# A change to a kernel

A Trainium2 kernel in raw Bass for eight cores. Each change is traced through the code before it is run; then its result is given, and at the end why.

## The inputs

From the reference program:

~~~python
kernel_name = 'mk_sandwich_d1_jaxref_2048_5f0d7f'
def setup_inputs(seed: int = 0):
    np.random.seed(seed)
    _w = jnp.asarray
    def _L0_attn_setup():
        import jax, jax.numpy as jnp
        import numpy as np
        import math
        D = 256
        N = 2048
        B = 8
        N_PLUS_1 = 2048
        key = jax.random.key(seed)
        k1, k2, k3, k4, k5 = jax.random.split(key, 5)
        scale = 1.0 / math.sqrt(D)
        return {'Z_in': jax.random.normal(k1, (B, D + 1, N), dtype=jnp.float32), 'A_l': jax.random.normal(k2, (D, D), dtype=jnp.float32) * scale, 'r_l': jax.random.normal(k3, (1,), dtype=jnp.float32), 'B_l': jax.random.normal(k4, (D, D), dtype=jnp.float32) * scale, 'C_l': jax.random.normal(k5, (D, D), dtype=jnp.float32) * scale}
    _L0_attn_in = _L0_attn_setup()
    def _L0_ffn_setup():
        import jax, jax.numpy as jnp
        import numpy as np
        HIDDEN = 2048
        INTER = 5632
        B, S = (2, 2048)
        def _ternary(key, shape):
            return jax.random.randint(key, shape, -1, 2).astype(jnp.float32)
        key = jax.random.key(seed)
        ks = jax.random.split(key, 7)
        x = jax.random.normal(ks[0], (B, S, HIDDEN), dtype=jnp.float32)
        gate_w = _ternary(ks[1], (INTER, HIDDEN))
        up_w = _ternary(ks[2], (INTER, HIDDEN))
        down_w = _ternary(ks[3], (HIDDEN, INTER))
        gate_s = jax.random.uniform(ks[4], (INTER,), minval=0.01, maxval=0.1, dtype=jnp.float32)
        up_s = jax.random.uniform(ks[5], (INTER,), minval=0.01, maxval=0.1, dtype=jnp.float32)
        down_s = jax.random.uniform(ks[6], (HIDDEN,), minval=0.01, maxval=0.1, dtype=jnp.float32)
        return {'x': x, 'gate_w': gate_w, 'up_w': up_w, 'down_w': down_w, 'gate_s': gate_s, 'up_s': up_s, 'down_s': down_s}
    _L0_ffn_in = _L0_ffn_setup()
    _d = {
        "L0_attn_Z_in": _L0_attn_in["Z_in"],
        "L0_attn_A_l": _L0_attn_in["A_l"],
        "L0_attn_r_l": _L0_attn_in["r_l"],
        "L0_attn_B_l": _L0_attn_in["B_l"],
        "L0_attn_C_l": _L0_attn_in["C_l"],
        "L0_ffn_gate_w": _L0_ffn_in["gate_w"],
        "L0_ffn_up_w": _L0_ffn_in["up_w"],
        "L0_ffn_down_w": _L0_ffn_in["down_w"],
        "L0_ffn_gate_s": _L0_ffn_in["gate_s"],
        "L0_ffn_up_s": _L0_ffn_in["up_s"],
        "L0_ffn_down_s": _L0_ffn_in["down_s"],
    }
    _x0 = _d["L0_attn_Z_in"]
    _d["L0_attn_Z_in"] = jax.random.normal(jax.random.fold_in(jax.random.key(seed), 1), (4, 2048, 2048), dtype=_x0.dtype)
    del _x0
    return _d
~~~

## The kernel

This version passes the check below. Parts that the changes do not touch are left out, as marked.

~~~python
from contextlib import ExitStack
import numpy as np
import ml_dtypes
import concourse.bass as bass
import concourse.mybir as mybir
from concourse.bass_utils import run_bass_kernel_spmd
F32 = mybir.dt.float32
BF16 = mybir.dt.bfloat16
AF = mybir.ActivationFunctionType
ALU = mybir.AluOpType
AX = mybir.AxisListType
P = 128
D = 2048
R = 1024
DT = R // P
NT = D // P
MQ = 512
NQ = D // MQ
J = 256
II = 5632
IT = II // P
HT = D // P
EPS = 1e-5
ORD = [2, 3, 0, 1, 4, 5, 6, 7]
BLKS = [4] * 9 + [8]
BASE = [sum(BLKS[:b]) for b in range(len(BLKS))]
NB = len(BLKS)
WS = 3
HS = 8
DS = 6
NM = IT
A11, A12, A21, A22, S1, S2, S4 = range(7)
S3 = A21
B11, B21, B12, B22, T1, T2, T4 = range(7)
T3 = B12
PROD = {1: (A11, B11), 2: (A12, B21), 3: (S4, B22), 4: (A22, T4),
        5: (S1, T1), 6: (S2, T2), 7: (S3, T3)}
C_RL, C_MK, C_OM, C_LM, C_GS, C_US = 0, 1, 9, 17, 18, 62
C_N = 106
ENGS = ("sync", "gpsimd", "scalar", "vector", "tensor")
OWN = {"scalar": "AC", "vector": "DV", "tensor": "PE"}
class Prog:
    def __init__(self, nc, es):
        self.nc, self.es = nc, es
        self.sems, self.count = {}, {}
        self.lists = {e: [] for e in ENGS}
    def bump(self, name, n):
        if name not in self.sems:
            self.sems[name] = self.es.enter_context(self.nc.semaphore(name))
            self.count[name] = 0
        self.count[name] += n
        return (name, self.count[name])
    def put(self, eng, fn, after=(), sem=None, n=1):
        tok = self.bump(sem, n) if sem else None
        self.lists[eng].append((tuple(after), fn, sem, n))
        return tok
    def pe(self, fn, after=(), sig=True):
        return self.put("tensor", fn, after, "PE" if sig else None)
    def dv(self, fn, after=()):
        return self.put("vector", fn, after, "DV")
    def ac(self, fn, after=()):
        return self.put("scalar", fn, after, "AC")
    def dma(self, eng, sem, out, in_, after=()):
        return self.put(eng, lambda e: e.dma_start(out, in_), after, sem, 16)
    def emit(self):
        with self.nc.Block() as blk:
            for ename in ENGS:
                def body(eng, ename=ename):
                    seen = {}
                    for after, fn, sem, n in self.lists[ename]:
                        for tok in after:
                            if tok is None:
                                continue
                            s, v = tok
                            if v > seen.get(s, 0):
                                eng.wait_ge(self.sems[s], v)
                                seen[s] = v
                        if fn is None:
                            continue
                        ins = fn(eng)
                        if sem is not None:
                            ins.then_inc(self.sems[sem], n)
                blk_fn = {"sync": blk.sync, "gpsimd": blk.gpsimd,
                          "scalar": blk.scalar, "vector": blk.vector,
                          "tensor": blk.tensor}[ename]
                blk_fn(body)
def build_nc():
    nc = bass.Bass("TRN2", target_bir_lowering=False,
                   dynamic_dma_scratch_size=4096)
    t_x = nc.dram_tensor("x", [R, D], F32, kind="ExternalInput")
    t_xtop = nc.dram_tensor("xtop", [J, D], F32, kind="ExternalInput")
    t_bc = nc.dram_tensor("bc", [P, 3, 2, J], F32, kind="ExternalInput")
    t_cpk = nc.dram_tensor("cpk", [P, C_N], F32, kind="ExternalInput")
    t_idm = nc.dram_tensor("idm", [P, 2, P], BF16, kind="ExternalInput")
    t_gu = nc.dram_tensor("gu", [NM, P, 4, R], F32, kind="ExternalInput")
    t_dw = nc.dram_tensor("dw", [II, D], F32, kind="ExternalInput")
    t_ds = nc.dram_tensor("dsr", [P, D], F32, kind="ExternalInput")
    t_y = nc.dram_tensor("y", [R, D], F32, kind="ExternalOutput")
    es = ExitStack()
    pg = Prog(nc, es)
    glob = ExitStack()
    def sb(name, shape, dtype=F32, stack=glob):
        return stack.enter_context(nc.sbuf_tensor(name, shape, dtype))
# ... lines 104 to 136 left out
    lnW = sb("lnW", [P, DT])
    rW = sb("rW", [P, DT])
    bW = sb("bW", [P, DT])
    nmW = sb("nmW", [P, DT])
    wpart = sb("wpart", [P, DT, NQ])
    qpart = sb("qpart", [P, DT, NQ])
    mqW = sb("mqW", [P, DT])
    qlast = sb("qlast", [P, 1])
    def views(size, *groups):
        out = []
        for group in groups:
            with ExitStack() as s:
                out.append([sb(n, sh, dt, s) for n, sh, dt in group])
        sb(f"hold{nc.sbuf_base}", [P, size // 4])
        return out
    ((vp, lc, pc), (stg,), (hdn, tmp, sg)) = views(
        28672,
        [("vp", [P, 2, D], F32), ("lc", [P, 2, D], BF16),
         ("pc", [P, D], BF16)],
        [("stg", [P, 3, 2, J], F32)],
        [("hdn", [P, HS, R], BF16), ("tmp", [P, 4, MQ], F32),
         ("sg", [P, 4, MQ], BF16)])
    ((att,), (acc,)) = views(
        65536, [("att", [P, NT, D], BF16)], [("acc", [P, DT, D], F32)])
    ((bop,), (_, bcb, amixb, gT, Xn, V), (x1r, junk)) = views(
        57344,
        [("bop", [P, 7, 8, MQ], BF16)],
        [("padA", [P, 32768 // 4], F32),
         ("bcb", [P, 2, 2, J], BF16), ("amixb", [P, 2, J], BF16),
         ("gT", [P, 2, J], BF16),
         ("Xn", [P, 2, D], BF16), ("V", [P, 2, D], BF16)],
        [("x1r", [P, 4, D], F32), ("junk", [P, D], BF16)])
    ((_, xT, xr), (wr, dwb), (dwx1, _, dsB, dwx0)) = views(
        67584,
        [("padB", [P, 22528 // 4], F32), ("xT", [P, 3, NT, P], BF16),
         ("xr", [P, 4, D], F32)],
        [("wr", [P, WS, 7, R], BF16), ("dwb", [P, DS, D], BF16)],
        [("dwx1", [P, D], BF16), ("padC", [P, 24576 // 4], F32),
         ("dsB", [P, D], F32), ("dwx0", [P, D], BF16)])
    psum = ExitStack()
    ps = psum.enter_context(nc.psum_tensor("ps", [P, 8, MQ], F32))
    def bank16(b):
        return ps[:, b, :].bitcast(BF16)
    T0B, TRB, LNB = (0, 1, 2, 3), (4, 5), (6, 7)
    tok_bank = {b: () for b in range(8)}
    XCUT = [(0, R), (R, D)]
    xtop_ld = {}
    for k, (lo, hi) in enumerate(XCUT):
        for jt in range(2):
            xtop_ld[(jt, k)] = pg.dma(
                "sync", f"xt{jt}{k}", xr[:, 2 + jt, lo:hi],
                t_xtop.ap()[jt * P:(jt + 1) * P, lo:hi])
    bc_t = pg.dma("gpsimd", "bc", bcb[:, :, :, :], t_bc.ap()[:, 0:2],
                  [xtop_ld[(0, 0)]])
    x_ld, spill, lnf_done, x1_tok = {}, {}, {}, {}
    xslot = [i % 4 for i in range(DT)]
    def load_x(i, after=()):
        dt = ORD[i]
        x_ld[i] = pg.dma("sync", f"xl{xslot[i]}", xr[:, xslot[i], :],
                         t_x.ap()[dt * P:(dt + 1) * P, :], after)
    load_x(0, [xtop_ld[(0, 1)]])
    idm_ld = pg.dma("sync", "idm", idm[:, :, :], t_idm.ap())
    cpk_ld = pg.dma("sync", "cpk", cpk[:, :], t_cpk.ap())
    load_x(1)
    amx_ld = pg.dma("sync", "amx", stg[:, 2, :, :], t_bc.ap()[:, 2])
    eps_t = pg.dv(lambda e: e.memset(eps_c[:, :], EPS))
    pg.ac(lambda e: e.activation(warm[:, :], eps_c[:, :], AF.Ln,
                                 bias=eps_c[:, :]), [eps_t])
    idle_t = pg.dv(lambda e: e.memset(att[:, NT - 1, 0:MQ], 0.0))
    def idle(n, after):
        for k in range(n):
            pg.pe(lambda e: e.matmul(
                ps[:, 3, :], att[:, NT - 1, 0:P], att[:, NT - 1, 0:MQ],
                start=True, stop=True), after if k == 0 else (), sig=False)
    idle(17, [idle_t, xtop_ld[(0, 0)]])
    g_t = []
    for kt in range(2):
        for it in range(2):
# ... lines 215 to 218 left out
        g_t.append(pg.ac(lambda e, kt=kt: e.copy(
            gT[:, kt, :], ps[:, LNB[kt], 0:J]), [t]))
        tok_bank[LNB[kt]] = (g_t[-1],)
    idle(8, [])
    for k, (lo, hi) in enumerate(XCUT):
        for jt in range(2):
            for c in range(lo // MQ, hi // MQ):
                t = pg.dv(lambda e, jt=jt, c=c: e.bn_stats(
                    bnx[:, jt, c, :], xr[:, 2 + jt, c * MQ:(c + 1) * MQ]),
                    [xtop_ld[(jt, k)]])
    for jt in range(2):
# ... lines 230 to 237 left out
    nb = pg.dv(lambda e: e.scalar_tensor_tensor(
        nbx[:, :], mvx[:, 1, 0:1], -1.0, rx[:, 1:2], ALU.mult, ALU.mult),
        [mvx_t, t])
    xn_t = {}
    for q in range(NQ):
        qs = slice(q * MQ, (q + 1) * MQ)
        xn_t[(0, q)] = pg.dv(lambda e, qs=qs: e.tensor_scalar(
            Xn[:, 0, qs], xr[:, 2, qs], mvx[:, 0, 0:1], rx[:, 0:1],
            ALU.subtract, ALU.mult), [t])
        xn_t[(1, q)] = pg.ac(lambda e, qs=qs: e.activation(
            Xn[:, 1, qs], xr[:, 3, qs], AF.Identity, scale=rx[:, 1:2],
            bias=nbx[:, :]), [nb])
    load_x(2, [xn_t[(0, 3)]])
# ... lines 251 to 253 left out
    def stats_chunk(i, c):
        sl = xslot[i]
        st_tok[i] = pg.dv(lambda e: e.bn_stats(
            bn6[:, c, :], xr[:, sl, c * MQ:(c + 1) * MQ]),
            [x_ld[i], st_tok.get(i - 1)])
    def stats_end(i):
        dt = ORD[i]
        t = pg.dv(lambda e: e.bn_aggr(
            mv1[:, dt, :], bn6[:, :, :].rearrange("p a b -> p (a b)")),
            [st_tok[i]])
        st_tok[i] = t
        nm_tok[i] = pg.dv(lambda e: e.tensor_scalar_mul(
            nmu1[:, dt:dt + 1], mv1[:, dt, 0:1], -1.0), [t])
        e1_tok[i] = pg.dv(lambda e: e.tensor_scalar(
            e1[:, dt:dt + 1], mv1[:, dt, 1:2], EPS, EPS, ALU.add, ALU.mult),
            [t])
    def prep_scale(i):
        dt = ORD[i]
        rl = cpk[:, C_RL:C_RL + 1]
        if dt < 2:
# ... lines 274 to 278 left out
            d = pg.dv(lambda e: e.tensor_tensor(
                sS[:, dt:dt + 1], sd1[:, dt:dt + 1],
                cpk[:, C_OM + dt:C_OM + dt + 1], ALU.mult), [a, cpk_ld])
            s_tok[i] = pg.dv(lambda e: e.scalar_tensor_tensor(
                sS[:, dt:dt + 1], cpk[:, C_MK + dt:C_MK + dt + 1], rl,
# ... lines 284 to 288 left out
    def prep_cast(i, half):
        dt, sl = ORD[i], xslot[i]
        hs = slice(half * R, (half + 1) * R)
        cast_tok[(i, half)] = pg.ac(lambda e: e.activation(
            pc[:, hs], xr[:, sl, hs], AF.Identity, bias=nmu1[:, dt:dt + 1]),
            [nm_tok[i], *pc_free])
    def evict(eng, out, in_, after):
        if eng == "scalar":
            return pg.ac(lambda e: e.copy(out, in_), after)
        return pg.dv(lambda e: e.tensor_copy(out, in_), after)
# ... lines 299 to 368 left out
        src = ps[:, bk - 1:bk + 1, :]
# ... lines 370 to 394 left out
    def epi(i, q):
        dt, bk, sl = ORD[i], t0_bank[(i, q)], xslot[i]
        qs = slice(q * MQ, (q + 1) * MQ)
        v_epi[(i, q)] = pg.dv(lambda e: e.scalar_tensor_tensor(
            vp[:, i % 2, qs], ps[:, bk, :], sS[:, dt:dt + 1], xr[:, sl, qs],
            ALU.mult, ALU.add, accum_out=nacc[:, dt, q:q + 1]),
            [t0_tok[(i, q)], s_tok[i], x1_tok.get(i - 2), *amx_t])
        tok_bank[bk] = (v_epi[(i, q)],)
    sq1_t, va_t, ra_t, sqb_t, ltr_t, lnfT_t = {}, {}, {}, {}, {}, {}
    bop_t = {}
    def square1(i, half):
        dt = ORD[i]
        hs = slice(half * R, (half + 1) * R)
        sq1_t[i] = pg.ac(lambda e: e.activation(
            lc[:, i % 2, hs], vp[:, i % 2, hs], AF.Square,
            accum_out=sq1[:, dt, half:half + 1]),
            [v_epi[(i, 2 * half + 1)], ltr_t.get(i - 2), sq1_t.get(i)])
    def norm_a_sum(i):
        dt = ORD[i]
        c = slice(dt, dt + 1)
        a = pg.dv(lambda e: e.reduce_sum(m1s[:, c], nacc[:, dt, :], AX.X),
                  [v_epi[(i, 3)]])
        va_t[i] = pg.dv(lambda e: e.scalar_tensor_tensor(
            va[:, c], m1s[:, c], -1.0 / (D * D), m1s[:, c],
            ALU.mult, ALU.mult), [a])
    def norm_a_var(i):
        dt = ORD[i]
        c = slice(dt, dt + 1)
        b = pg.dv(lambda e: e.reduce_sum(q1s[:, c], sq1[:, dt, :], AX.X),
                  [sq1_t[i]])
        ra_t[i] = pg.dv(lambda e: e.scalar_tensor_tensor(
            va[:, c], q1s[:, c], 1.0 / D, va[:, c], ALU.mult, ALU.add),
            [va_t[i], b])
    def norm_a_dv(i):
        norm_a_sum(i)
        norm_a_var(i)
    def norm_a_ac(i):
        dt = ORD[i]
        c = slice(dt, dt + 1)
        a = pg.ac(lambda e: e.activation(
            lnA[:, c], va[:, c], AF.Ln, bias=e1[:, c]), [ra_t[i], e1_tok[i]])
        ra_t[i] = pg.ac(lambda e: e.activation(
            rN[:, c], lnA[:, c], AF.Exp, scale=-0.5), [a])
    cn_t = {}
    def x1(i):
        dt, sl = ORD[i], xslot[i]
        c = slice(dt, dt + 1)
        x1_tok[i] = pg.dv(lambda e: e.scalar_tensor_tensor(
            xr[:, sl, :], vp[:, i % 2, :], rN[:, c], xr[:, sl, :],
            ALU.mult, ALU.add, accum_out=s2a[:, c]),
            [ra_t[i], sq1_t[i]])
        spill[i] = pg.dma("sync", f"sp{i}",
                          t_y.ap()[dt * P:(dt + 1) * P, :], xr[:, sl, :],
                          [x1_tok[i]])
    def square2(i):
        dt, sl = ORD[i], xslot[i]
        sqb_t[i] = pg.ac(lambda e: e.activation(
            lc[:, i % 2, :], xr[:, sl, :], AF.Square,
            accum_out=q2a[:, dt:dt + 1]), [x1_tok[i], sq1_t[i]])
    def norm_b_dv(i):
        dt = ORD[i]
        c = slice(dt, dt + 1)
        a = pg.dv(lambda e: e.scalar_tensor_tensor(
            vb[:, c], s2a[:, c], -1.0 / (D * D), s2a[:, c],
            ALU.mult, ALU.mult), [x1_tok[i]])
        cn_t[i] = pg.dv(lambda e: e.scalar_tensor_tensor(
            cN[:, c], m1s[:, c], -1.0 / D, rN[:, c], ALU.mult, ALU.mult),
            [ra_t[i]])
        sqb_t[i] = pg.dv(lambda e: e.scalar_tensor_tensor(
            vb[:, c], q2a[:, c], 1.0 / D, vb[:, c], ALU.mult, ALU.add),
            [a, sqb_t[i]])
    def norm_b_ac(i):
        dt, sl = ORD[i], xslot[i]
        c = slice(dt, dt + 1)
        a = pg.ac(lambda e: e.activation(
            lnB[:, c], vb[:, c], AF.Ln, bias=eps_c[:, :]), [sqb_t[i]])
        a = pg.ac(lambda e: e.activation(
            r2[:, c], lnB[:, c], AF.Exp, scale=-0.5), [a])
        b = pg.dv(lambda e: e.scalar_tensor_tensor(
            ng2[:, c], s2a[:, c], -1.0 / D, r2[:, c], ALU.mult, ALU.mult),
            [a])
        lnf_done[i] = pg.ac(lambda e: e.activation(
            lc[:, i % 2, :], xr[:, sl, :], AF.Identity, scale=r2[:, c],
            bias=ng2[:, c]), [b])
    def ltr(i):
# ... lines 480 to 491 left out
                       bop[:, (B11, B21, B12, B22)[g + 2 * (dt // 4)], :,
                           o:o + P],
                       bank16(bk).rearrange("p (k c) -> p k c", c=P), [t])
            tok_bank[bk] = (ev,)
            lnfT_t.setdefault(dt // 4, {})[g] = ev
        ltr_t[i] = t
        if dt >= 4 and i < DT - 2:
            t_sums(i)
    def t_sums(i):
        dt = ORD[i]
        o = (dt % 4) * P
        for out, in0, in1 in ((T1, B12, B11), (T2, B22, T1), (T4, B21, T2)):
            bop_t[out] = pg.dv(lambda e, out=out, in0=in0, in1=in1:
                               e.tensor_tensor(
                bop[:, out, :, o:o + P], bop[:, in0, :, o:o + P],
                bop[:, in1, :, o:o + P], ALU.subtract),
                [*lnfT_t[0].values(), *lnfT_t[1].values(),
                 bop_t.get(in1)])
    w_ld, dw_ld, w_free = {}, {}, {}
    def load_w(m, after=()):
        s = m % WS
        w_ld[m] = pg.dma("gpsimd", f"w{s}", wr[:, s, 0:4, :],
                         t_gu.ap()[m], after)
    def dw_at(gi):
        return {IT - 2: dwx0, IT - 1: dwx1}.get(gi, dwb[:, gi % DS, :])
    def load_dw(gi, after=()):
        dw_ld[gi] = pg.dma("gpsimd", f"d{gi % DS}", dw_at(gi)[:, :],
                           t_dw.ap()[gi * P:(gi + 1) * P, :], after)
    def t0_pe(i, q):
        for nt in range(NT):
            t0_mm(i, q, nt)
    def t0(i, q):
        t0_pe(i, q)
        epi(i, q)
    def chunks(i):
        return [lambda c=c: stats_chunk(i, c) for c in range(4)]
    def ends(i):
        stats_end(i)
        prep_scale(i)
    def amix_cast():
        amx_t.append(pg.ac(lambda e: e.copy(
            amixb[:, :, :], stg[:, 2, :, :]), [amx_ld]))
    def phase(q, side, ts):
        done = {t: 0 for t in ts}
        for nt in range(NT):
            score_mm(q, nt)
            for t in ts:
                i, tq, lo = t
                if nt >= lo:
                    upto = -(-(nt + 1 - lo) * NT // (NT - lo))
                    for k in range(done[t], upto):
                        t0_mm(i, tq, k)
                    done[t] = upto
            if nt % 2 == 1:
                for f in side.get(nt // 2, ()):
                    f()
    v_mm(0, (0, 1))
# ... lines 549 to 585 left out
    for i in range(2, DT):
# ... lines 587 to 607 left out
        t0_pe(i, 2)
        if i + 1 < DT:
            prep_tr(i + 1, (0,))
            for nt in range(4):
                t0_mm(i, 3, nt)
            prep_tr(i + 1, (1,))
        norm_b_dv(p)
        norm_b_ac(p)
        if i + 3 < DT:
            load_x(i + 3, [spill[p], lnf_done[p]])
        square1(i, 0)
        epi(i, 2)
        for nt in range(4 if i + 1 < DT else 0, NT):
            t0_mm(i, 3, nt)
        epi(i, 3)
        square1(i, 1)
    sl_t, hd_t, hd_gi, hd_last = {}, {}, {}, {}
    sg_free = {q: tuple(pc_free) for q in range(4)}
    acc_t = {}
    def silu(gi, q, src, after):
        sl_t[q] = pg.ac(lambda e: e.activation(
            sg[:, q, :], src, AF.Silu, scale=cpk[:, C_GS + gi:C_GS + gi + 1]),
            [*after, *sg_free[q]])
        return sl_t[q]
    def gated(gi, h, q, src, after):
        if gi < HS:
            free = x1_tok[6 + gi // 4]
        else:
            free = hd_last[gi - HS]
        t = pg.dv(lambda e: e.scalar_tensor_tensor(
            hdn[:, gi % HS, h * MQ:(h + 1) * MQ], src,
            cpk[:, C_US + gi:C_US + gi + 1], sg[:, q, :],
            ALU.mult, ALU.mult), [*after, sl_t[q], free])
        sg_free[q] = (t,)
        hd_gi[(gi, h)] = t
        return t
    def plain_pe(m, gi, h, bk):
        for ht in range(HT):
            t = pg.pe(lambda e, ht=ht: e.matmul(
                ps[:, bk, :],
                wr[:, m, gi * 2 + ht // 8, (ht % 8) * P:(ht % 8 + 1) * P],
                bop[:, (B11, B21, B12, B22)[2 * h + ht // 8], ht % 8, :],
                start=(ht == 0), stop=(ht == HT - 1)),
                [w_ld[m], *lnfT_t[h].values(), *tok_bank[bk]]
                if ht == 0 else (), sig=(ht == HT - 1))
        w_free[m] = t
        return t
    def plain_post(m, gi, h, bk, t):
        f = gated if m else silu_of
        tok_bank[bk] = (f(gi, h, 2 + gi, ps[:, bk, :], [t]),)
    def silu_of(gi, h, q, src, after):
        return silu(gi, q, src, after)
    RING, CB = (4, 6, 7), 5
    cmb, st, tmp_free, tmp_n = {}, {}, {}, [0]
    def combos(m):
        u = wr[:, m % WS, :, :]
        def one(out, in0, in1, op, *needs):
            def f():
                cmb[(m, out)] = pg.dv(lambda e: e.tensor_tensor(
                    u[:, out, :], u[:, in0, :], u[:, in1, :], op),
                    [w_ld[m], *(cmb[(m, n)] for n in needs)])
            return f
        return [one(S1, A21, A22, ALU.add),
                one(S2, S1, A11, ALU.subtract, S1),
                one(S4, A12, S2, ALU.subtract, S2),
                one(S3, A11, A21, ALU.subtract)]
    def copied(m, name, bk, t):
        k = tmp_n[0] % 4
        tmp_n[0] += 1
        c = pg.ac(lambda e: e.copy(tmp[:, k, :], ps[:, bk, :]),
                  [t, *tmp_free[k]])
        st[(m, name)] = (k, c)
        tok_bank[bk] = (c,)
    def joined_up(m, name, bk, t, li, h):
        k, c = st[(m, name)]
        a = pg.dv(lambda e: e.tensor_tensor(
            tmp[:, k, :], tmp[:, k, :], ps[:, bk, :], ALU.add), [t, c])
        tok_bank[bk] = (a,)
        tmp_free[k] = (used(m, li, h, tmp[:, k, :], a),)
    def used(m, li, h, src, after):
        gi, q = 2 * (m // 2) + li, 2 * li + h
        if m % 2 == 0:
            return silu(gi, q, src, [after])
        return gated(gi, h, q, src, [after])
    def product(m, k):
        a_bk = RING[2 * (m - 2) % 3]
        b_bk = RING[(2 * (m - 2) + 1) % 3]
        bk = {2: CB, 5: b_bk, 3: b_bk}.get(k, a_bk)
        ws, bs = PROD[k]
        need = [w_ld[m], *tok_bank[bk], cmb.get((m, ws)), bop_t.get(bs),
                *(lnfT_t[bs // 2].values() if bs < T1 and k != 7 else ())]
        for c in range(8):
            t = pg.pe(lambda e, c=c: e.matmul(
                ps[:, bk, :], wr[:, m % WS, ws, c * P:(c + 1) * P],
                bop[:, bs, c, :], start=(k in (1, 2, 5) and c == 0),
                stop=(c == 7), skip_group_check=(k not in (1, 2))),
                need if c == 0 else (), sig=(c == 7))
        if k == 1:
            copied(m, "P1", bk, t)
        elif k == 2:
            joined_up(m, "P1", bk, t, 0, 0)
        elif k == 6:
            copied(m, "U2", bk, t)
        elif k == 5:
            st[(m, "P5")] = t
            tok_bank[bk] = (t,)
        elif k == 7:
            copied(m, "U3", bk, t)
            joined_up(m, "U3", b_bk, st[(m, "P5")], 1, 1)
        elif k == 4:
            tok_bank[bk] = (used(m, 1, 0, ps[:, bk, :], t),)
        else:
            joined_up(m, "U2", bk, t, 0, 1)
            w_free[m] = t
    part_t = {}
    def acc_part(tt, ks, banks, name):
        src = ps[:, banks[0]:banks[-1] + 1, :].rearrange("p a b -> p (a b)")
        acc_t[(tt, name)] = pg.dv(lambda e: e.tensor_tensor(
            acc[:, tt, ks], acc[:, tt, ks], src, ALU.add),
            [part_t[banks[-1] % 4], acc_t[tt]])
        for bk in banks:
            tok_bank[bk] = (acc_t[(tt, name)],)
    def down_mm(b, tt, banks, order, sig):
        for k, (li, hc) in enumerate(order):
            gi = BASE[b] + li
            w = [hd_gi[(gi, tt // 4)], dw_ld[gi]]
            if li == 0:
                w += tok_bank[banks[hc]]
            t = pg.pe(lambda e, gi=gi, li=li, hc=hc: e.matmul(
                ps[:, banks[hc], :],
                hdn[:, gi % HS, tt * P:(tt + 1) * P],
                dw_at(gi)[:, hc * MQ:(hc + 1) * MQ],
                start=(li == 0), stop=(li == BLKS[b] - 1)), w,
                sig=(k == len(order) - 1 or sig(li, hc)))
            part_t[hc] = t
        return t
    def acc_add(b, tt, banks, t):
        src = ps[:, banks[0]:banks[0] + 4, :]
        dst = acc[:, tt, :].rearrange("p (a b) -> p a b", b=MQ)
        if b == 0:
            acc_t[tt] = pg.dv(lambda e: e.tensor_copy(dst, src), [t])
        else:
            acc_t[tt] = pg.dv(lambda e: e.tensor_tensor(
                dst, dst, src, ALU.add), [t, acc_t[tt]])
        for bk in banks:
            tok_bank[bk] = (acc_t[tt],)
    def never(li, hc):
        return False
    def down(b, tt):
        nb = BLKS[b]
        t = down_mm(b, tt, (0, 1, 2, 3),
                    [(li, hc) for li in range(nb) for hc in range(4)], never)
        if tt == DT - 1:
            for li in range(nb):
                hd_last[BASE[b] + li] = t
        acc_add(b, tt, (0, 1, 2, 3), t)
    last = DT - 1
# ... lines 765 to 779 left out
    ltr(last)
    t_sums(last)
    tmp_free[0] = tmp_free[1] = (ltr_t[6],)
    tmp_free[2] = tmp_free[3] = (ltr_t[7],)
    product(2, 1)
    product(2, 2)
    for gi in range(4):
        i = 5 + gi // 2
        load_dw(gi, [spill[i], lnf_done[i]])
    for n, (m, gi) in enumerate(((0, 0), (0, 1), (1, 0), (1, 1))):
        t = plain_pe(m, gi, 1, n)
        plain_post(m, gi, 1, n, t)
        if n == 1:
            load_w(3, [w_free[0]])
            for f in combos(2):
                f()
    bop_t[T3] = pg.dv(lambda e: e.tensor_tensor(
        bop[:, T3, :, :], bop[:, B22, :, :], bop[:, B12, :, :], ALU.subtract),
        [w_free[1], *lnfT_t[1].values()])
    load_w(4, [w_free[1]])
    for m in range(2, NM):
        b = next(k for k in range(NB) if 2 * (m // 2) < BASE[k] + BLKS[k])
        n = m - BASE[b]
        cs = combos(m + 1) if m + 1 < NM else [lambda: None] * 4
        n_d = (0, 3, 3, 2)[n] if 0 < b and n < 4 else 0
        done = (0, 0, 3, 6, 8)[min(n, 4)]
        product(m, 6)
        cs[0]()
        product(m, 5)
        cs[1]()
        if n_d:
            down(b - 1, done)
        product(m, 7)
        cs[2]()
        if m + 1 < NM:
            product(m + 1, 1)
            if n_d == 3:
                down(b - 1, done + 1)
            product(m, 4)
            cs[3]()
            product(m + 1, 2)
            if n_d:
                down(b - 1, done + n_d - 1)
            product(m, 3)
            if m + 3 < NM:
                load_w(m + 3, [w_free[m]])
            if m == 2:
                for gi in range(4, DS):
                    load_dw(gi, [spill[7], lnf_done[7]])
        if b > 0 and n == 3:
            for li in range(BLKS[b - 1]):
                gi = BASE[b - 1] + li + DS
                if gi < BASE[-1] + 2:
                    load_dw(gi, [hd_last[gi - DS]])
        if m == NM - 4:
            for gi in range(BASE[-1] + 2, IT - 2):
                load_dw(gi, [hd_last[gi - DS]])
        if m == NM - 3:
            load_dw(IT - 2, [w_free[NM - 3]])
            ds_ld = pg.dma("sync", "dsb", dsB[:, :], t_ds.ap(),
                           [w_free[NM - 3]])
        if m == NM - 2:
            load_dw(IT - 1, [w_free[NM - 2]])
    b = NB - 1
    inv = {dt: i for i, dt in enumerate(ORD)}
    t = down_mm(b, 0, (0, 1, 2, 3),
                [(li, hc) for li in range(6) for hc in range(4)], never)
    product(NM - 1, 4)
    product(NM - 1, 3)
    t = down_mm(b, 0, (0, 1, 2, 3),
                [(li, hc) for li in (6, 7) for hc in range(4)], never)
    acc_add(b, 0, (0, 1, 2, 3), t)
    x1_at = {0: 0, 2: 1, 6: 2, 7: 3}
    x1_ld = {}
    for tt, s in x1_at.items():
        lo = 3 * MQ if tt == 6 else 0
        x1_ld[tt] = pg.dma("sync", f"xo{tt}", x1r[:, s, lo:],
                           t_y.ap()[tt * P:(tt + 1) * P, lo:],
                           [spill[inv[tt]], w_free[NM - 1]])
    by_bank = [(li, hc) for hc in range(4) for li in range(BLKS[b])]
    w_t, sq_t, mq_t, vw_t, nm_t, rw_t, bw_t, nrm_t = ({} for _ in range(8))
    LAST = DT - 1
    def scaled(tt, ks, s, name):
        w_t[(tt, name)] = pg.dv(lambda e: e.scalar_tensor_tensor(
            acc[:, tt, ks], acc[:, tt, ks], 1.0, dsB[:, ks], ALU.mult,
            ALU.mult, accum_out=s), [acc_t[(tt, name)], ds_ld])
    def squares(tt, ks, s, name):
        sq_t[(tt, name)] = pg.ac(lambda e: e.activation(
            junk[:, ks], acc[:, tt, ks], AF.Square, accum_out=s),
            [w_t[(tt, name)], junk_t[0], w_free[NM - 1]])
        junk_t[0] = sq_t[(tt, name)]
    def means(tt):
        c = slice(tt, tt + 1)
        nm_t[tt] = pg.put("gpsimd", lambda e: e.tensor_scalar_mul(
            nmW[:, c], wsum[:, c], -1.0 / D), [w_t[(tt, None)]], "GP")
        a = pg.put("gpsimd", lambda e: e.tensor_tensor(
            mqW[:, c], nmW[:, c], nmW[:, c], ALU.mult), [nm_t[tt]], "GP")
        mq_t[tt] = pg.put("gpsimd", lambda e: e.tensor_scalar(
            vw[:, c], mqW[:, c], -1.0, EPS, ALU.mult, ALU.add), [a], "GP")
    def rstd(tt):
        c = slice(tt, tt + 1)
        n = len(PIECES.get(tt, (0,)))
        a = mq_t[tt]
        for k in range(n - 1 if tt < LAST else 0):
            a = pg.ac(lambda e, k=k: e.activation(
                vw[:, c], qpart[:, tt, k:k + 1], AF.Identity, scale=1.0 / D,
                bias=vw[:, c]), [a, sq_t[(tt, k)]])
        q = (qlast[:, :] if tt == LAST else
             qpart[:, tt, n - 1:n] if n > 1 else wsq[:, c])
        a = pg.ac(lambda e: e.activation(
            lnW[:, c], q, AF.Ln, scale=1.0 / D, bias=vw[:, c]),
            [a, sq_t[(tt, n - 1 if n > 1 else None)]])
        rw_t[tt] = pg.ac(lambda e: e.activation(
            rW[:, c], lnW[:, c], AF.Exp, scale=-0.5), [a])
        bw_t[tt] = pg.ac(lambda e: e.activation(
            bW[:, c], nmW[:, c], AF.Identity, scale=rW[:, c],
            bias=cN[:, c]), [nm_t[tt], rw_t[tt], cn_t[inv[tt]]])
    def normed(tt, lo=0, hi=D):
        c, ks = slice(tt, tt + 1), slice(lo, hi)
        nrm_t[tt] = pg.ac(lambda e: e.activation(
            acc[:, tt, ks], acc[:, tt, ks], AF.Identity,
            scale=rW[:, c], bias=bW[:, c]), [bw_t[tt]])
    def add_up(tt, hi=D):
        pg.put("gpsimd", lambda e: e.dma_start(
            t_y.ap()[tt * P:(tt + 1) * P, :hi], acc[:, tt, :hi],
            accum_op=ALU.add), [nrm_t[tt], spill[inv[tt]]], "ya", 16)
    def store(tt, lo, hi):
        ks = slice(lo, hi)
        d = pg.dv(lambda e: e.tensor_tensor(
            acc[:, tt, ks], acc[:, tt, ks], x1r[:, x1_at[tt], ks], ALU.add),
            [nrm_t[tt], x1_ld[tt]])
        pg.dma("sync", f"y{lo // MQ}", t_y.ap()[tt * P:(tt + 1) * P, ks],
               acc[:, tt, ks], [d])
    def joined(tt):
        n = len(PIECES[tt])
        t = None
        for k in range(1, n):
            in0 = wpart[:, tt, 0:1] if k == 1 else wsum[:, tt:tt + 1]
            t = pg.put("gpsimd", lambda e, k=k, in0=in0: e.tensor_tensor(
                wsum[:, tt:tt + 1], in0, wpart[:, tt, k:k + 1], ALU.add),
                [w_t[(tt, n - 1)], t], "GP")
        w_t[(tt, None)] = t
        means(tt)
    def joined_last(tt):
        c = slice(tt, tt + 1)
        a = pg.dv(lambda e: e.reduce_sum(
            wsum[:, c], wpart[:, tt, :], AX.X), [w_t[(tt, 3)]])
        b = pg.dv(lambda e: e.reduce_sum(
            wsq[:, c], qpart[:, tt, :], AX.X), [sq_t[(tt, 2)], eps_q])
        a2 = pg.dv(lambda e: e.scalar_tensor_tensor(
            vw[:, c], wsum[:, c], -1.0 / (D * D), wsum[:, c],
            ALU.mult, ALU.mult), [a])
        mq_t[tt] = pg.dv(lambda e: e.scalar_tensor_tensor(
            vw[:, c], wsq[:, c], 1.0 / D, vw[:, c], ALU.mult, ALU.add),
            [a2, b])
        nm_t[tt] = pg.dv(lambda e: e.tensor_scalar_mul(
            nmW[:, c], wsum[:, c], -1.0 / D), [a])
    def whole(tt):
        acc_t[(tt, None)] = acc_t[tt]
        scaled(tt, slice(0, D), wsum[:, tt:tt + 1], None)
        squares(tt, slice(0, D), wsq[:, tt:tt + 1], None)
        means(tt)
    two, four = ((0, 1), (2, 3)), ((0, 0), (1, 1), (2, 2), (3, 3))
    PIECES = {3: two, 4: two, 5: two, 6: ((0, 1), (2, 2), (3, 3)), 7: four}
    def cols(tt, j):
        lo, hi = PIECES[tt][j]
        return slice(lo * MQ, (hi + 1) * MQ)
    def taken(tt, j):
        lo, hi = PIECES[tt][j]
        acc_part(tt, cols(tt, j),
                 [4 * (tt % 2) + k for k in range(lo, hi + 1)], j)
    def summed(tt, j):
        scaled(tt, cols(tt, j), wpart[:, tt, j:j + 1], j)
        q = (qlast[:, :] if (tt, j) == (LAST, 3) else
             qpart[:, tt, j:j + 1])
        squares(tt, cols(tt, j), q, j)
    eps_q = pg.dv(lambda e: e.memset(qpart[:, LAST, 3:4], EPS * D))
    junk_t = [None]
    for tt in range(DT):
        banks = (0, 1, 2, 3) if tt % 2 == 0 else (4, 5, 6, 7)
        if tt > 0:
            ends_at = [hi for lo, hi in PIECES.get(tt, ())]
            t = down_mm(b, tt, banks, by_bank,
                        lambda li, hc: hc in ends_at and li == BLKS[b] - 1)
        if tt not in PIECES:
            if tt > 0:
                acc_add(b, tt, banks, t)
                rstd(tt - 1)
            whole(tt)
            if tt > 0:
                normed(tt - 1)
            if tt == 2:
                add_up(1)
                store(0, 0, R)
                store(0, R, D)
            continue
        taken(tt, 0)
        summed(tt, 0)
        if tt in (4, 5):
            store(2, (tt - 4) * R, (tt - 3) * R)
        taken(tt, 1)
        rstd(tt - 1)
        if tt < LAST:
            normed(tt - 1)
            summed(tt, 1)
            for j in range(2, len(PIECES[tt])):
                taken(tt, j)
                summed(tt, j)
            joined(tt)
            if tt > 3:
                add_up(tt - 1)
    tt = LAST
    summed(tt, 1)
    normed(tt - 1, 0, 3 * MQ)
    add_up(tt - 1, 3 * MQ)
    for j in (2, 3):
        taken(tt, j)
        summed(tt, j)
    joined_last(tt)
    rstd(tt)
    c = slice(tt - 1, tt)
    nrm_t[tt - 1] = pg.dv(lambda e: e.tensor_scalar(
        acc[:, tt - 1, 3 * MQ:], acc[:, tt - 1, 3 * MQ:], rW[:, c], bW[:, c],
        ALU.mult, ALU.add), [bw_t[tt - 1], sq_t[(tt - 1, 2)]])
    store(tt - 1, 3 * MQ, D)
    for k in range(4):
        normed(tt, k * MQ, (k + 1) * MQ)
        store(tt, k * MQ, (k + 1) * MQ)
    pg.put("sync", None,
           [(n, pg.count[n]) for n in ("ya", "y0", "y1", "y2", "y3")])
    pg.emit()
    psum.close()
    glob.close()
    es.close()
    return nc
def kernel(L0_attn_Z_in, L0_attn_A_l, L0_attn_r_l, L0_attn_B_l, L0_attn_C_l,
           L0_ffn_gate_w, L0_ffn_up_w, L0_ffn_down_w, L0_ffn_gate_s,
           L0_ffn_up_s, L0_ffn_down_s):
    f32 = np.float32
    Z = np.asarray(L0_attn_Z_in, dtype=f32)
    A_l = np.asarray(L0_attn_A_l, dtype=f32)
    r_l = np.asarray(L0_attn_r_l, dtype=f32)
    B_l = np.asarray(L0_attn_B_l, dtype=f32)
    C_l = np.asarray(L0_attn_C_l, dtype=f32)
    gate_w = np.asarray(L0_ffn_gate_w, dtype=f32)
    up_w = np.asarray(L0_ffn_up_w, dtype=f32)
    down_w = np.asarray(L0_ffn_down_w, dtype=f32)
    gate_s = np.asarray(L0_ffn_gate_s, dtype=f32)
    up_s = np.asarray(L0_ffn_up_s, dtype=f32)
    down_s = np.asarray(L0_ffn_down_s, dtype=f32)
    def pack_w(w):
        return w.T.reshape(HT, P, IT, P).transpose(2, 1, 0, 3).reshape(
            IT, P, D)
    def two(m):
        return m.reshape(2, P, J).transpose(1, 0, 2)
    gu = np.stack([pack_w(gate_w), pack_w(up_w)])
    gu = np.ascontiguousarray(
        gu.reshape(2, IT // 2, 2, P, D).transpose(1, 0, 3, 2, 4)).reshape(
            NM, P, 4, R)
    dw = np.ascontiguousarray(down_w.T)
    ds = np.ascontiguousarray(np.broadcast_to(down_s.reshape(1, D), (P, D)))
# ... lines 1041 to 1043 left out
    for c in range(8):
        b, h = c // 2, c % 2
        xr = np.ascontiguousarray(Z[b, h * R:(h + 1) * R, :])
        xtop = np.ascontiguousarray(Z[b, :J, :])
        amix = A_l.T if h == 0 else np.zeros((J, J), f32)
# ... lines 1049 to 1057 left out
        cpk[P - 1, C_LM] = 0.0
        cpk[:, C_GS:C_GS + IT] = gate_s.reshape(IT, P).T
        cpk[:, C_US:C_US + IT] = up_s.reshape(IT, P).T
        idm = np.stack([eye, eye * (0.0 if h == 0 else 1.0)], axis=1)
        in_maps.append({
            "x": xr, "xtop": xtop, "bc": bc, "cpk": cpk,
            "idm": np.ascontiguousarray(idm).astype(ml_dtypes.bfloat16),
            "gu": gu, "dw": dw, "dsr": ds,
# ... lines 1066 to 1068 left out
    for c in range(8):
        b, h = c // 2, c % 2
        out[b, h * R:(h + 1) * R, :] = res.results[c]["y"]
    return out
~~~

## The check

Each version is built for the chip and then run in the instruction-level simulator with its race detector on. The run must end, and the outputs must be finite and agree with the reference within bounds. A version can fail by a data race, a semaphore race, a deadlock, NaN or inf, wrong values, a read of memory that it has not written, or a refusal by the build. The simulator fills memory that was never written with NaN and refuses most reads of bytes that still belong to an earlier tile. The race detector takes semaphore waits and drains, with what follows from them, as order. Queue order serves between TensorE's matmuls and transposes, except in the row-tile case below; on another engine it does not order a compute instruction's write after an earlier compute instruction's read, whatever the distance. It also counts as data races, when nothing orders them, two engines on one PSUM bank and 32-partition quadrant, reads included; two matmuls from different row tiles of one tiling mode into one bank and quadrant; and two Pool instructions in which different Q7 cores both read or both write the same 16 partitions, the cores being counted from each operand's start partition. A wait on an engine's compute instruction covers its earlier compute instructions. Most reads of SBUF or PSUM bytes last written under another tensor's name are refused, padding included.

## Change 1, to the kernel above

~~~diff
--- before.py
+++ after.py
@@ -22,7 +22,7 @@
 HT = D // P
 EPS = 1e-5
 ORD = [2, 3, 0, 1, 4, 5, 6, 7]
-BLKS = [4] * 9 + [8]
+BLKS = [6] + [4] * 7 + [10]
 BASE = [sum(BLKS[:b]) for b in range(len(BLKS))]
 NB = len(BLKS)
 WS = 3
@@ -166,13 +166,14 @@
          ("gT", [P, 2, J], BF16),
          ("Xn", [P, 2, D], BF16), ("V", [P, 2, D], BF16)],
         [("x1r", [P, 4, D], F32), ("junk", [P, D], BF16)])
-    ((_, xT, xr), (wr, dwb), (dwx1, _, dsB, dwx0)) = views(
+    ((_, xT, xr), (wr, dwb), (dwy, dsB, hdy, _, dwx, hdx)) = views(
         67584,
         [("padB", [P, 22528 // 4], F32), ("xT", [P, 3, NT, P], BF16),
          ("xr", [P, 4, D], F32)],
         [("wr", [P, WS, 7, R], BF16), ("dwb", [P, DS, D], BF16)],
-        [("dwx1", [P, D], BF16), ("padC", [P, 24576 // 4], F32),
-         ("dsB", [P, D], F32), ("dwx0", [P, D], BF16)])
+        [("dwy", [P, D], BF16), ("dsB", [P, D], F32),
+         ("hdy", [P, R], BF16), ("padC", [P, 14336 // 4], F32),
+         ("dwx", [P, 3, D], BF16), ("hdx", [P, R], BF16)])
     psum = ExitStack()
     ps = psum.enter_context(nc.psum_tensor("ps", [P, 8, MQ], F32))
     def bank16(b):
@@ -513,9 +514,12 @@
         w_ld[m] = pg.dma("gpsimd", f"w{s}", wr[:, s, 0:4, :],
                          t_gu.ap()[m], after)
     def dw_at(gi):
-        return {IT - 2: dwx0, IT - 1: dwx1}.get(gi, dwb[:, gi % DS, :])
+        if gi == IT - 1:
+            return dwy
+        return dwx[:, gi - (IT - 4), :] if gi >= IT - 4 else dwb[:, gi % DS, :]
     def load_dw(gi, after=()):
-        dw_ld[gi] = pg.dma("gpsimd", f"d{gi % DS}", dw_at(gi)[:, :],
+        sem = f"dx{gi}" if gi >= IT - 4 else f"d{gi % DS}"
+        dw_ld[gi] = pg.dma("gpsimd", sem, dw_at(gi)[:, :],
                            t_dw.ap()[gi * P:(gi + 1) * P, :], after)
     def t0_pe(i, q):
         for nt in range(NT):
@@ -629,13 +633,16 @@
             sg[:, q, :], src, AF.Silu, scale=cpk[:, C_GS + gi:C_GS + gi + 1]),
             [*after, *sg_free[q]])
         return sl_t[q]
+    def hd_at(gi):
+        return {IT - 2: hdx, IT - 1: hdy}.get(gi, hdn[:, gi % HS, :])
     def gated(gi, h, q, src, after):
         if gi < HS:
             free = x1_tok[6 + gi // 4]
         else:
-            free = hd_last[gi - HS]
+            free = (w_free[NM - 3 + gi % 2] if gi >= IT - 2 else
+                    hd_last[gi - HS])
         t = pg.dv(lambda e: e.scalar_tensor_tensor(
-            hdn[:, gi % HS, h * MQ:(h + 1) * MQ], src,
+            hd_at(gi)[:, h * MQ:(h + 1) * MQ], src,
             cpk[:, C_US + gi:C_US + gi + 1], sg[:, q, :],
             ALU.mult, ALU.mult), [*after, sl_t[q], free])
         sg_free[q] = (t,)
@@ -735,7 +742,7 @@
                 w += tok_bank[banks[hc]]
             t = pg.pe(lambda e, gi=gi, li=li, hc=hc: e.matmul(
                 ps[:, banks[hc], :],
-                hdn[:, gi % HS, tt * P:(tt + 1) * P],
+                hd_at(gi)[:, tt * P:(tt + 1) * P],
                 dw_at(gi)[:, hc * MQ:(hc + 1) * MQ],
                 start=(li == 0), stop=(li == BLKS[b] - 1)), w,
                 sig=(k == len(order) - 1 or sig(li, hc)))
@@ -801,8 +808,9 @@
         b = next(k for k in range(NB) if 2 * (m // 2) < BASE[k] + BLKS[k])
         n = m - BASE[b]
         cs = combos(m + 1) if m + 1 < NM else [lambda: None] * 4
-        n_d = (0, 3, 3, 2)[n] if 0 < b and n < 4 else 0
-        done = (0, 0, 3, 6, 8)[min(n, 4)]
+        plan = (3, 3, 2, 0) if b == 1 else (0, 3, 3, 2)
+        n_d = plan[n] if 0 < b and n < 4 else 0
+        done = sum(plan[:n])
         product(m, 6)
         cs[0]()
         product(m, 5)
@@ -813,13 +821,13 @@
         cs[2]()
         if m + 1 < NM:
             product(m + 1, 1)
-            if n_d == 3:
+            if n_d:
                 down(b - 1, done + 1)
             product(m, 4)
             cs[3]()
             product(m + 1, 2)
-            if n_d:
-                down(b - 1, done + n_d - 1)
+            if n_d == 3:
+                down(b - 1, done + 2)
             product(m, 3)
             if m + 3 < NM:
                 load_w(m + 3, [w_free[m]])
@@ -832,29 +840,29 @@
                 if gi < BASE[-1] + 2:
                     load_dw(gi, [hd_last[gi - DS]])
         if m == NM - 4:
-            for gi in range(BASE[-1] + 2, IT - 2):
+            for gi in range(BASE[-1] + 2, IT - 4):
                 load_dw(gi, [hd_last[gi - DS]])
         if m == NM - 3:
-            load_dw(IT - 2, [w_free[NM - 3]])
-            ds_ld = pg.dma("sync", "dsb", dsB[:, :], t_ds.ap(),
-                           [w_free[NM - 3]])
+            for gi in range(IT - 4, IT - 1):
+                load_dw(gi, [w_free[NM - 3]])
         if m == NM - 2:
             load_dw(IT - 1, [w_free[NM - 2]])
+            ds_ld = pg.dma("sync", "dsb", dsB[:, :], t_ds.ap(),
+                           [w_free[NM - 2]])
     b = NB - 1
     inv = {dt: i for i, dt in enumerate(ORD)}
     t = down_mm(b, 0, (0, 1, 2, 3),
-                [(li, hc) for li in range(6) for hc in range(4)], never)
+                [(li, hc) for li in range(8) for hc in range(4)], never)
     product(NM - 1, 4)
     product(NM - 1, 3)
     t = down_mm(b, 0, (0, 1, 2, 3),
-                [(li, hc) for li in (6, 7) for hc in range(4)], never)
+                [(li, hc) for li in (8, 9) for hc in range(4)], never)
     acc_add(b, 0, (0, 1, 2, 3), t)
-    x1_at = {0: 0, 2: 1, 6: 2, 7: 3}
+    x1_at = {4: 0, 5: 1, 6: 2, 7: 3}
     x1_ld = {}
     for tt, s in x1_at.items():
-        lo = 3 * MQ if tt == 6 else 0
-        x1_ld[tt] = pg.dma("sync", f"xo{tt}", x1r[:, s, lo:],
-                           t_y.ap()[tt * P:(tt + 1) * P, lo:],
+        x1_ld[tt] = pg.dma("sync", f"xo{tt}", x1r[:, s, :],
+                           t_y.ap()[tt * P:(tt + 1) * P, :],
                            [spill[inv[tt]], w_free[NM - 1]])
     by_bank = [(li, hc) for hc in range(4) for li in range(BLKS[b])]
     w_t, sq_t, mq_t, vw_t, nm_t, rw_t, bw_t, nrm_t = ({} for _ in range(8))
@@ -968,15 +976,10 @@
             whole(tt)
             if tt > 0:
                 normed(tt - 1)
-            if tt == 2:
-                add_up(1)
-                store(0, 0, R)
-                store(0, R, D)
+                add_up(tt - 1)
             continue
         taken(tt, 0)
         summed(tt, 0)
-        if tt in (4, 5):
-            store(2, (tt - 4) * R, (tt - 3) * R)
         taken(tt, 1)
         rstd(tt - 1)
         if tt < LAST:
@@ -986,22 +989,22 @@
                 taken(tt, j)
                 summed(tt, j)
             joined(tt)
-            if tt > 3:
+            if tt - 1 not in x1_at:
                 add_up(tt - 1)
+            else:
+                store(tt - 1, 0, R)
+                store(tt - 1, R, D)
     tt = LAST
+    normed(tt - 1)
     summed(tt, 1)
-    normed(tt - 1, 0, 3 * MQ)
-    add_up(tt - 1, 3 * MQ)
-    for j in (2, 3):
-        taken(tt, j)
-        summed(tt, j)
+    taken(tt, 2)
+    summed(tt, 2)
+    store(tt - 1, 0, R)
+    taken(tt, 3)
+    summed(tt, 3)
     joined_last(tt)
     rstd(tt)
-    c = slice(tt - 1, tt)
-    nrm_t[tt - 1] = pg.dv(lambda e: e.tensor_scalar(
-        acc[:, tt - 1, 3 * MQ:], acc[:, tt - 1, 3 * MQ:], rW[:, c], bW[:, c],
-        ALU.mult, ALU.add), [bw_t[tt - 1], sq_t[(tt - 1, 2)]])
-    store(tt - 1, 3 * MQ, D)
+    store(tt - 1, R, D)
     for k in range(4):
         normed(tt, k * MQ, (k + 1) * MQ)
         store(tt, k * MQ, (k + 1) * MQ)
~~~

### Trace

**Step 1. The hunks.**
1. `BLKS = [6] + [4]*7 + [10]`: BASE = 0, 6, 10, 14, 18, 22, 26, 30, 34; NB = 9; sum 44 = IT.
2. Third view of the 67584-byte region: names `dwy, dsB, hdy, dwx, hdx` over `wr`.
3. `dw_at`/`load_dw`: gi 40–42 go to `dwx`, 43 to `dwy`; semaphores `dx40`–`dx43`.
4. `hd_at`/`gated`: gi 42 goes to `hdx`, 43 to `hdy`, freed by `w_free[41]` and `w_free[42]`.
5. `down_mm` reads `hd_at(gi)`.
6. `plan`, `n_d`, `done` in the m loop.
7. The second and third `down` calls change conditions.
8. Late `load_dw` calls and `ds_ld` move; first tail `down_mm` takes li 0–7, then 8, 9; `x1_at = {4,5,6,7}`, full rows.
9. Tail: `add_up` for tiles 0–3, `store` for 4–7; semaphores `ya`, `y0`–`y3`.

**Step 2. Bytes of the new view.** A `wr` slot is 7·1024·2 = 14336 B: slot 0 is 0–14336, slot 1 to 28672, slot 2 to 43008, `dwb` to 67584.
- `dwy` 0–4096, `dsB` 4096–12288, `hdy` 12288–14336: all in slot 0.
- `padC` 14336–28672 covers slot 1.
- `dwx` 28672–40960, `hdx` 40960–43008: slot 2.

The total of 43008 fits, and the `views` size is unchanged. Slot 2's last user is m = 41, slot 0's is m = 42, slot 1's is m = 43. `load_w(m+3)` stops at m = 40, so no later weight load lands in slots 0 or 2. The waits `w_free[NM-3]` (slot 2) and `w_free[NM-2]` (slot 0) match. `product(m, 3)` follows every product of m on TensorE and waits on `cmb[(m, S4)]`; `product(m, 7)` waits on S3. The combo writes are therefore covered.

**Step 3. Does `done = sum(plan[:n])` cover eight tiles?**
- b = 0: m = 2..5, `0 < b` false, no downs.
- b = 1: m = 6 (n = 0) gives n_d 3, done 0, tiles 0, 1, 2; m = 7 tiles 3, 4, 5; m = 8 gives n_d 2, done 6, tiles 6 and 7 (`done + 1`); m = 9 none.
- b = 2: m = 11 tiles 0–2, m = 12 tiles 3–5, m = 13 tiles 6, 7.
- b = 8: m = 34..43; for n ≥ 4, n_d = 0 and the slice gives 8.

Each tile is visited once per block.

**Step 4. Is `hd_last[gi - HS]` defined when `gated` needs it?** `product(m+1, 2)` with m+1 odd gates gi = m inside iteration m.
- b = 1: iteration 6 gates gi 6, 7 (< HS, `x1_tok[7]`). Iteration 8: `down(0, 7)` runs after `product(9, 1)` and sets `hd_last[0..5]`, then `product(9, 2)` gates gi 8 with `hd_last[0]`. Defined, thanks to the moved call.
- `down(0, 0)` at m = 6 needs `hd_gi[(4..5, h)]`, made in iterations 4–5, and `dw_ld[0..5]`, loaded by m = 2.
- b = 2: gi 10, 11 need `hd_last[2], [3]`; gi 12, 13 need `[4], [5]`. `hd_last[6..9]` appears at m = 13; gi 14 is gated at m = 14.
- Last block: gi 34–37 use `[26..29]`; gi 38–41 use `[30..33]`, set at m = 37.

gi 34–41 occupy slots 2,3,4,5,6,7,0,1, all distinct. gi 42 (h = 0) is gated in iteration 42 with `w_free[41]`. gi 43 is gated by `product(43, 7)` and `product(43, 4)`, after `w_free[42]` exists. No missing key.

**Step 5. Down-weight ring.** At n = 3 of block b, loads are `BASE[b-1] + li + 6` when < 36.
- m = 9: gi 6..11 after `hd_last[0..5]`, needed from m = 11.
- m = 13: 12..15; m = 17: 16..19; on to m = 33: 32..35; m = 37: 36..39 are skipped.
- Block 2 (gi 10–13) is used from m = 15 with all four loaded; block 7 (30–33) from m = 35.
- m = 40: `range(36, 40)` after `hd_last[30..33]`.

gi 34–39 take slots 4,5,0,1,2,3, distinct. A load on `d{s}` waits `hd_last[gi-6]`, whose matmuls waited on the earlier load of that semaphore, so each wait value has one way to be met. `dx40`–`dx43` carry one DMA each. f32 to bf16 casting goes through the gpsimd queue; the Trainium skill, DMA: Bandwidth & Descriptors, places casting DMAs on GpSimd. `dsB` is f32 to f32 on sync.

**Step 6. Tail matmuls, tile 0.** li 0–7 need gi 34–41 with h = 0, all gated by iteration 41, and `dw_ld[40], [41]` issued at m = 41. li 8, 9 need `hd_gi[(42,0)]` and `hd_gi[(43,0)]`, the latter from `product(43, 4)` just before. `start` is at li 0, `stop` at li 9. Banks 0–3 against RING 4, 6, 7 and CB 5: no sharing. `hdx` and `hdy` get both halves written (h = 1 by `product(43,3)` and `product(43,7)`) before tiles 4–7 read them through `hd_gi[(gi, tt // 4)]`.

**Step 7. Tail values.**
- tt = 1: rstd(0), normed(0), add_up(0). tt = 2: tile 1. tt = 3: normed(2), add_up(2). tt = 4: add_up(3).
- tt = 5: store(4) in two halves; tt = 6: store(5).
- tt = 7: rstd(6) in the loop; then normed(6) whole, stores of 6; tile 7 in quarters.

Every tile is output once. `normed(6)` on ScalarE waits `bw_t[6]`, a later ScalarE instruction than `squares(6, 2)`, so the in-place write follows those reads. `add_up` waits `spill`; `store` waits `x1_ld`, which waited `spill` and finished reading those `t_y` rows. `x1r` overlays `bop`; its loads wait `w_free[43]`, the last product.

**Step 8. Shared output semaphores.** `store` uses `y{lo // MQ}`: `y0` gets tiles 4, 5, 6, 7 (64); `y2` likewise 64; `y1`, `y3` 16 each; `ya` 64. The one wait is the final `pg.count[n]`, met only when all increments have landed. All five names exist, so the list builds. Several stores in flight on one semaphore touch disjoint rows.

**Step 9. Cycles.** The gpsimd queue holds `add_up(tt-1)` after `means(tt)`; it waits `nrm_t[tt-1]`, whose chain needs only `means(tt-1)`, earlier on that queue. Down-weight loads at m = 9 wait TensorE work of m = 8. All tokens are defined before use in program order, so each wait points backwards. The `acc` copy at m = 6 follows VectorE waits on `x1_tok[7]` at gi 4, 5, after the attention phase; the `att` readers sit partly in omitted lines, but the copy waits on TensorE token `t`, later than all of them.

**Step 10. Weighing.** No index, slot or wait was found missing. The riskiest new access is the `gated` write into `hdy`/`hdx` and the DMAs into `dwx`, `dwy`, `dsB` over live `wr` slots; `free = w_free[NM - 3 + gi % 2]` and the `w_free[NM-3]`, `w_free[NM-2]` waits close them. The version is expected to pass.

Verdict before the run: it passes the check (chance of passing: 85 in 100).

### Result

The version passed the check.

## Why change 1 passed

A near version failed with a semaphore race:

~~~text
SemaphoreRace: PE (I-7675) waits for semaphore $126 d0 >= 112, which can be met by Pool (I-259) (incremented it to 112) and also by Pool (I-266) (incremented it to 128): on hardware the wait may pass after either.
~~~

From that version to this one:

~~~diff
--- before.py
+++ after.py
@@ -519,5 +519,6 @@
         return dwx[:, gi - (IT - 4), :] if gi >= IT - 4 else dwb[:, gi % DS, :]
     def load_dw(gi, after=()):
-        dw_ld[gi] = pg.dma("gpsimd", f"d{gi % DS}", dw_at(gi)[:, :],
+        sem = f"dx{gi}" if gi >= IT - 4 else f"d{gi % DS}"
+        dw_ld[gi] = pg.dma("gpsimd", sem, dw_at(gi)[:, :],
                            t_dw.ap()[gi * P:(gi + 1) * P, :], after)
     def t0_pe(i, q):
@@ -639,7 +640,6 @@
             free = x1_tok[6 + gi // 4]
         else:
-            free = hd_last.get(gi - HS)
-            if gi >= IT - 2:
-                free = w_free[NM - 3 + gi % 2]
+            free = (w_free[NM - 3 + gi % 2] if gi >= IT - 2 else
+                    hd_last[gi - HS])
         t = pg.dv(lambda e: e.scalar_tensor_tensor(
             hd_at(gi)[:, h * MQ:(h + 1) * MQ], src,
@@ -809,5 +809,5 @@
         n = m - BASE[b]
         cs = combos(m + 1) if m + 1 < NM else [lambda: None] * 4
-        plan = (2, 3, 3, 0) if b == 1 else (0, 3, 3, 2)
+        plan = (3, 3, 2, 0) if b == 1 else (0, 3, 3, 2)
         n_d = plan[n] if 0 < b and n < 4 else 0
         done = sum(plan[:n])
@@ -822,11 +822,11 @@
         if m + 1 < NM:
             product(m + 1, 1)
-            if n_d == 3:
+            if n_d:
                 down(b - 1, done + 1)
             product(m, 4)
             cs[3]()
             product(m + 1, 2)
-            if n_d:
-                down(b - 1, done + n_d - 1)
+            if n_d == 3:
+                down(b - 1, done + 2)
             product(m, 3)
             if m + 3 < NM:
~~~

The exposed place is the down-weight ring. `dwb` has DS = 6 slots, each with a semaphore `d{gi % DS}`. A load of gi ≥ 6 waits `hd_last[gi - DS]`, whose matmuls already waited on that semaphore's previous load. The new loads of gi 40–42 wait only `w_free[NM - 3]`. `sem = f"dx{gi}" if gi >= IT - 4 else f"d{gi % DS}"` gives them and gi 43 one semaphore each.

The near version kept `d{gi % DS}`. `d0` then counts gi 0, 6, …, 36 (seventh load, 7·16 = 112) and gi 42 (eighth, 128), the two values in the message. `d1` reaches the same two with gi 37 and gi 43, but if waits are numbered too, only gi 36 and gi 42 lie seven Pool instructions apart. So I-259 is likely the load of gi 36, I-266 that of gi 42, and I-7675 the first tail matmul on `dw_ld[36]`. Nothing orders the gi 42 load after the gi 36 load has landed.

The rule behind the message: an increment that a wait did not count must be ordered after the wait or after the increments that the wait counted. The Trainium skill, DMA: Bandwidth & Descriptors, agrees: with two DMAs in flight on one semaphore, the later one's engine completions can fill the count early.

In the original kernel gi 42 also used `d0`. There gi 36 opened the last block, loaded at m = 35, ahead of `load_w(39)` on the Pool queue; TensorE first waited `dw_ld[36]` in the tail as well. Products before `w_free[41]` waited for `load_w(39)`; what ordered gi 42 after gi 36 there is not settled here; in the near version gi 36 follows the last weight load, `load_w(43)`.

The trace in hindsight. The forecast was right. Step 5 decided it: ring loads wait `hd_last[gi-6]`, and `dx40`–`dx43` carry one DMA each, exactly the line the near version lacked. It did not test what sharing `d0` between gi 36 and 42 would do.

Step 6 says "all gated by iteration 41": with h = 0, gi 40 is gated by `product(41, 2)` in iteration 40, and gi 41 by `product(41, 4)` in iteration 41, so the claim holds; the slots, `done` values and counts 64/16/64 also recount correctly. Step 4 is false in one detail: gi 7 is gated in iteration 7, by `product(7, 7)` and `product(7, 4)`, not in iteration 6; its wait on `x1_tok[7]` is as stated, so the conclusion stands.

Step 9's `acc` over `att` argument rested partly on left-out lines; the pass settles it for the simulator, not for the chip.

To carry over. When a DMA is moved out of a ring into a buffer of its own and its wait changes, check whether it still increments the ring slot's semaphore while that slot's previous load may be in flight and still has a waiter.
